# A change to a kernel

A Trainium2 kernel in raw Bass. Each change is traced through the code before it is run; then its result is given, and at the end why.

## The inputs

From the reference program:

~~~python
kernel_name = 'mk_seq_postln_d2_jaxref_r8_01b096'
~~~

The reference program's inputs, by name, type and shape:

~~~text
L0_attn_hidden: float32 [2, 1024, 128]
L0_attn_Wk: float32 [128, 128]
L0_attn_Wv: float32 [128, 128]
L0_attn_Wr: float32 [128, 128]
L0_attn_Wo: float32 [128, 128]
L0_attn_time_decay: float32 [128]
L0_attn_time_first: float32 [128]
L0_attn_time_mix_key: float32 [128]
L0_attn_time_mix_value: float32 [128]
L0_attn_time_mix_receptance: float32 [128]
L0_ffn_kernel: bfloat16 [128, 128]
L0_ffn_input_scale: float32 [1]
L0_ffn_kernel_scale: float32 [1]
L0_ffn_bias: bfloat16 [128]
L1_attn_W_in: float32 [512, 128]
L1_attn_conv_w: float32 [256, 4]
L1_attn_conv_b: float32 [256]
L1_attn_k_ssm: float32 [256, 512]
L1_attn_D_skip: float32 [256]
L1_attn_W_out: float32 [128, 256]
L1_ffn_w_r1: float32 [128, 32]
L1_ffn_b_r1: float32 [32]
L1_ffn_w_r2: float32 [32, 8]
L1_ffn_b_r2: float32 [8]
L1_ffn_w_h1: float32 [128, 32]
L1_ffn_b_h1: float32 [32]
L1_ffn_w_h2: float32 [32, 1]
L1_ffn_b_h2: float32 [1]
L1_ffn_expert_w1: float32 [8, 256, 64]
L1_ffn_expert_b1: float32 [8, 64]
L1_ffn_expert_w2: float32 [8, 64, 384]
L1_ffn_expert_b2: float32 [8, 384]
L1_ffn_w_s1: float32 [256, 64]
L1_ffn_b_s1: float32 [64]
L1_ffn_w_s2: float32 [64, 384]
L1_ffn_b_s2: float32 [384]
L1_ffn_shared_weight: float32 []
L1_ffn_w_f1: float32 [128, 256]
L1_ffn_b_f1: float32 [256]
L1_ffn_w_f2: float32 [256, 128]
L1_ffn_b_f2: float32 [128]
L1_ffn_integration_weight: float32 [128]
L1_ffn_mu: float32 [128]
~~~

## The kernel

This version passes the check below. Parts that the changes do not touch are left out, as marked.

~~~python
from contextlib import ExitStack
import numpy as np
import concourse.bass as bass
from concourse import mybir
ALU = mybir.AluOpType
ACT = mybir.ActivationFunctionType
F32 = mybir.dt.float32
BF16 = mybir.dt.bfloat16
U32 = mybir.dt.uint32
P = 128
BATCH = 2
SEQ = 1024
WIN = 256
CHUNKS = SEQ // WIN
TOK = BATCH * WIN
TILES = TOK // P
HALVES = WIN // P
INNER = 256
CC = INNER // P
TAPS = 4
KLEN = 512
EXPERTS = 8
HID = 64
PAIRS = EXPERTS * HID // P
CTRL = 3 * P
# ... lines 26 to 29 left out
BETA, GATE, ALPHA = 1, 2, 0
JOBS = ((0, 0), (0, 1), (1, 0), (2, 0), (1, 1), (3, 0), (2, 1), (3, 1))
NJ = len(JOBS)
TAIL = ("f1a", "f1b", "h1", "f2", "halt")
SLOTS = 3
# ... lines 35 to 40 stand in the diff
V_ALL = 20
W_K, W_V, W_R, W_O = 0, P, 2 * P, 3 * P
W_A = 4 * P
W_IN, W_OUT = 0, 2 * INNER
W_B = W_OUT + CC * P
# ... lines 46 to 57 left out
C_ID, C_FWD = 0, P
C_INV = C_FWD + HALVES * 2 * WIN
C_EG = C_INV + 4 * WIN
C_E24 = C_EG + PAIRS
C_RANK = C_E24 + 1
C_PM = C_RANK + EXPERTS
C_PM3 = C_PM + 3
# ... lines 65 to 67 left out
def constants():
    c = np.zeros((P, C_ALL), np.float32)
    c[:, C_ID:C_ID + P] = np.eye(P)
    t = np.arange(WIN)
    freqs = np.concatenate([np.arange(0, WIN, 2), np.arange(1, WIN, 2)])
    angle = np.pi * np.outer(2 * freqs + 1, t).astype(np.float64) / (2 * WIN)
    fwd = np.concatenate([np.cos(angle), -np.sin(angle)]).T
    inv = np.concatenate([np.cos(angle), -np.sin(angle)]) / WIN
    c[:, C_FWD:C_INV] = fwd.reshape(HALVES, P, 2 * WIN).transpose(1, 0, 2).reshape(P, -1)
    c[:, C_INV:C_EG] = inv.reshape(4, P, WIN).transpose(1, 0, 2).reshape(P, -1)
# ... lines 78 to 80 left out
    c[:, C_RANK:C_PM] = EXPERTS - np.arange(EXPERTS)
    for part in range(3):
        c[part * EXPERTS:(part + 1) * EXPERTS, C_PM + part] = 1.0
# ... lines 84 to 87 left out
class Steps:
    def __init__(self, eng, sem):
        self.eng, self.sem, self.base, self.n = eng, sem, 0, 0
    def chunk(self, c, per):
        self.base, self.n, self.per = c * per, 0, per
    def go(self, ins):
        ins.then_inc(self.sem, 1)
        self.n += 1
    def wait(self):
        self.eng.wait_ge(self.sem, self.base + self.n)
    def link(self, ins):
        self.go(ins)
        self.wait()
    def end(self):
        assert self.n == self.per, (self.n, self.per)
def variance(dve, steps, y, scratch, var_ready):
    stats, mv, ve, rstd = scratch
    tiles = y.shape[1]
    for j in range(tiles):
        steps.go(dve.bn_stats(stats[:, j, :], y[:, j, :]))
    steps.wait()
    steps.go(dve.memset(ve[:, :], EPS))
    for j in range(tiles):
        steps.go(dve.bn_aggr(mv[:, j, :], stats[:, j, :]))
    steps.wait()
    dve.tensor_tensor(ve[:, :], mv[:, :, 1], ve[:, :], ALU.add).then_inc(var_ready, 1)
def normalise(dve, steps, y, dst, scratch, ready):
    stats, mv, ve, rstd = scratch
    tiles = y.shape[1]
    for j in range(tiles):
        ins = dve.tensor_scalar(dst[:, j, :], y[:, j, :], mv[:, j, 0:1], rstd[:, j:j + 1], ALU.subtract, ALU.mult)
        if j < tiles - 1:
            steps.go(ins)
    ins.then_inc(ready, 1)
def after(eng, sem, count):
    if not isinstance(count, int) or count > 0:
        eng.wait_ge(sem, count)
def two_layers(nc, x_tok, x_feat, vecs, bias8, rows, bcast, biasE, w_a, w_b, k_time, d_skip, w_c, w64, w32, const, consts, out):
    ds = bass.ds
    with ExitStack() as keep:
        def sb(name, shape, dt=F32, stack=keep):
            return stack.enter_context(nc.sbuf_tensor(name, shape, dt))
        def ps(name, shape, dt=F32, stack=keep):
            return stack.enter_context(nc.psum_tensor(name, shape, dt))
        def sem(name):
            return keep.enter_context(nc.semaphore(name))
        PIECES = BATCH + CC
        def project_piece(pe, dst, n):
            if n < BATCH:
                for h in range(HALVES):
                    at = dst[:, h * INNER:(h + 1) * INNER]
# ... lines 139 to 154 left out
        ident = cst[:, C_ID:C_ID + P]
        ones3 = cstb[0:3, S_ONE:S_ALL]
        neghalf = sb("neghalf", [P, TILES])
        rowsplit = sb("rowsplit", [3, R_ALL], BF16)
        be2split = sb("be2split", [3 * EXPERTS, CTRL], BF16)
# ... lines 160 to 162 left out
        wout = sb("wout", [P, CC * P])
        wc = sb("wc", [P, W_C])
        xall = sb("xall", [P, CHUNKS * TILES, P])
# ... lines 166 to 168 left out
        SPN = BATCH * INNER
        abc = sb("abc", [P, 3, 2, 2, SPN])
        tt = sb("tt", [P, 2, SPN])
        ys = sb("ys", [P, CC, TOK])
        normB = [sb(f"{n}B", [P, TILES, w] if w > 1 else [P, TILES]) for n, w in (("stats", 6), ("mv", 2), ("ve", 1), ("rstd", 1))]
# ... lines 174 to 177 left out
        gate_done = sem("gate_done")
# ... lines 179 to 184 left out
        bsteps = Steps(None, b_steps)
        def forward_half(pe, c, e, banks):
            after(pe, prod_done, 2 * c + e)
            for ri in range(2):
                for kh in range(HALVES):
                    ins = pe.matmul(banks[ri][:, :].rearrange("p (b c) -> p b c", b=BATCH), cst[:, C_FWD + kh * 2 * WIN + (2 * ri + e) * P:][:, 0:P],
                                    xtm[:, c, kh:kh + HALVES + 1:HALVES, :], start=(kh == 0), stop=(kh == HALVES - 1))
            ins.then_inc(fwd_done, 1)
        def inverse_half(pe, c, cc, dst):
            pe.wait_ge(Z_ready, 4 * (c + 1))
            z = abc[:, max(c - 1, 0) % 3, :, :, :]
            for b in range(BATCH):
                for e in range(2):
                    for ri in range(2):
                        at = ri if c == 0 else 1 - ri
                        ins = pe.matmul(dst[:, b * WIN:(b + 1) * WIN], z[:, e, at, b * INNER + cc * P:b * INNER + (cc + 1) * P],
                                        cst[:, C_INV + (2 * ri + e) * WIN:][:, 0:WIN], start=(e == 0 and ri == 0), stop=(e == 1 and ri == 1))
            ins.then_inc(inv_done, 1)
        def project_block(pe, c, dst):
            pe.wait_ge(gate_done, CC * (c + 1))
            for j in range(TILES):
                for cc in range(CC):
                    ins = pe.matmul(dst[:, j * P:(j + 1) * P], ys[:, cc, j * P:(j + 1) * P], wout[:, cc * P:(cc + 1) * P],
                                    start=(cc == 0), stop=(cc == CC - 1))
            ins.then_inc(out_done, 1)
        def products(dve, c, e, banks):
            s = bsteps
            s.eng = dve
            wide = lambda a: a.rearrange("p (b c) -> p b c", b=BATCH)
            both = lambda a: a.rearrange("p r (b c) -> p r b c", b=BATCH)
            taps = lambda d, ri: spec[:, e, ri, d, :].unsqueeze(1).to_broadcast([P, BATCH, INNER])
            taps2 = lambda d: spec[:, e, :, d, :].unsqueeze(2).to_broadcast([P, 2, BATCH, INNER])
            x2 = lambda a: a.unsqueeze(1).to_broadcast([P, 2, BATCH, INNER])
# ... lines 218 to 220 left out
            if c == 0:
                s.go(dve.tensor_tensor(both(now), x2(xr), taps2(0), ALU.mult))
# ... lines 223 to 225 left out
            s.go(dve.tensor_tensor(wide(tt[:, 0, :]), xi, taps(0, 1), ALU.mult))
            if c < CHUNKS - 1:
# ... lines 228 to 236 left out
            else:
                s.go(dve.tensor_tensor(now[:, 0, :], now[:, 0, :], tt[:, 0, :], ALU.subtract))
# ... lines 239 to 243 left out
            if c < CHUNKS - 1:
                s.go(dve.tensor_tensor(both(late), x2(xr), taps2(1), ALU.mult))
                s.go(dve.tensor_tensor(wide(tt[:, 0, :]), xi, taps(1, 1), ALU.mult))
# ... lines 247 to 249 left out
                s.go(dve.tensor_tensor(late[:, 0, :], late[:, 0, :], tt[:, 0, :], ALU.subtract))
                s.go(dve.tensor_tensor(late[:, 1, :], late[:, 1, :], tt[:, 1, :], ALU.add))
# ... lines 252 to 254 left out
        def residual(dve, c, src):
            at = xall[:, c * TILES:(c + 1) * TILES, :].rearrange("p j d -> p (j d)")
            dve.wait_ge(out_done, c + 1)
            dve.tensor_tensor(at, src[:, :], at, ALU.add).then_inc(res_read, 1)
        def long_norm(dve, c):
            bsteps.eng = dve
            at = xall[:, c * TILES:(c + 1) * TILES, :]
            dve.wait_ge(res_read, c + 1)
            variance(dve, bsteps, at, normB, b_var)
            dve.wait_ge(b_rstd, c + 1)
            normalise(dve, bsteps, at, at, normB, x3_ready)
        consts_in = sem("consts_in")
        a_in = sem("a_in")
        b_in = sem("b_in")
        c_in = sem("c_in")
        with ExitStack() as st:
            hT = wc[:, 0:BATCH * (1 + SEQ)].rearrange("p (b t) -> p b t", b=BATCH)
            h2T = sb("h2T", [P, BATCH, TAPS - 1 + SEQ], F32, st)
            h2w = sb("h2w", [P, BATCH, TAPS - 1 + WIN], F32, st)
# ... lines 274 to 287 stand in the diff
            kt = wc[:, BATCH * (1 + SEQ):BATCH * (1 + SEQ) + KLEN // P * INNER].rearrange("p (k c) -> p k c", c=INNER)
            dskip = sb("dskip", [1, INNER], F32, st)
            q32 = sb("q32", [P, TOK], F32, st)
            qm = sb("qm", [P, TOK], F32, st)
            kf = sb("kf", [P, 2, P], F32, st)
            mx = sb("mx", [P, BATCH, 1 + SEQ], F32, st)
            num = sb("num", [P, BATCH, 1 + SEQ], F32, st)
            den = sb("den", [P, BATCH, 1 + SEQ], F32, st)
# ... lines 296 to 311 stand in the diff
            y1b = sb("y1b", [P, TILES, P], BF16, st)
            y2b = sb("y2b", [P, TILES, P], BF16, st)
            psk, psv, psr, pso, pst, psf, pst2, psp = [ps(f"bankA{i}", [P, 512], F32, st) for i in range(8)]
            def round_fp8(steps, src, dst, tmp, r):
                eng = steps.eng
                steps.link(eng.tensor_scalar(tmp.bitcast(U32), src.bitcast(U32), 0x7F800000, None, ALU.bitwise_and))
                steps.link(eng.tensor_scalar(tmp, tmp, 2.0 ** -6, 1.5 * 2.0 ** 20, ALU.max, ALU.mult))
                steps.link(eng.tensor_tensor(src, src, tmp, ALU.add))
                steps.link(eng.tensor_tensor(src, src, tmp, ALU.subtract))
                over = float(np.float32(3.4028234e38) / np.float32(464.0))
                r(eng.tensor_scalar(dst, src, over, 1.0 / over, ALU.mult, ALU.mult))
# ... lines 323 to 329 stand in the diff
            spec_kept = sem("spec_kept")
            decay_exp = sem("decay_exp")
# ... lines 332 to 337 stand in the diff
            kv_copied = sem("kv_copied")
            mx_ready = sem("mx_ready")
            decay_expo = sem("decay_expo")
            key_expo = sem("key_expo")
            dif_ready = sem("dif_ready")
            relu_ready = sem("relu_ready")
            exp_state = sem("exp_state")
            exp_out = sem("exp_out")
            scans_done = sem("scans_done")
            rwkv_ready = sem("rwkv_ready")
            wo_done = sem("wo_done")
            var1, var2 = sem("a_var1"), sem("a_var2")
            rstd1, rstd2 = sem("a_rstd1"), sem("a_rstd2")
            x1_ready = sem("x1_ready")
# ... lines 352 to 357 left out
            x2_ready = sem("x2_ready")
# ... lines 359 to 364 left out
            late_split = sem("late_split")
            block = st.enter_context(nc.Block())
            def pair(ap2):
                return ap2.rearrange("p (b t) -> p b t", b=BATCH)
            def flat(ap3):
                return ap3.rearrange("p j d -> p (j d)")
            cur = lambda a, c: a[:, :, ds(c * WIN + 1, WIN)]
            prev = lambda a, c: a[:, :, ds(c * WIN, WIN)]
            def valid(c):
                return not isinstance(c, int) or 0 <= c < CHUNKS
            def turns(eng, one, ahead=0):
                for c in range(CHUNKS + 3):
                    one(c)
            @block.sync
            def _(sp):
                sp.dma_start(vec[:, :], vecs).then_inc(vec_in, 16)
                sp.dma_start(wa[:, :], w_a).then_inc(vec_in, 16)
                sp.dma_start(k8[:, :], bias8[0:P, :]).then_inc(q_in, 16)
                sp.dma_start(kbias[:, :], bias8[P:P + 1, :].rearrange("a n -> (a n)").partition_broadcast(P)).then_inc(q_in, 16)
# ... lines 384 to 398 stand in the diff
            def _(act):
                act.dma_start(hT[:, :, 1:1 + WIN], x_feat[:, :, 0:WIN]).then_inc(first_in, 16)
                act.dma_start(cstb[:, :], consts).then_inc(consts_in, 16)
                act.dma_start(rowf[:, :], rows.partition_broadcast(3)).then_inc(consts_in, 16)
                for part in range(3):
                    act.dma_start(bef[part * EXPERTS:(part + 1) * EXPERTS, :], biasE).then_inc(consts_in, 16)
                act.dma_start(kt[:, :, :], k_time.rearrange("(b p) c -> p b c", p=P)).then_inc(b_in, 16)
                act.dma_start(dskip[:, :], d_skip).then_inc(b_in, 16)
                act.dma_start(wb[:, :], w_b[:, 0:W_OUT]).then_inc(b_in, 16)
                act.dma_start(cst[:, :], const).then_inc(consts_in, 16)
                act.wait_ge(vec_in, 2 * 16)
                act.activation(der[:, DTD:DTD + 1], vec[:, V_TD:V_TD + 1], ACT.Exp).then_inc(decay_exp, 1)
                def pieces(c, some):
                    if valid(c):
# ... lines 413 to 418 stand in the diff
                        after(act, piece_done, (c - 3) * PIECES)
                        act.activation(h2w[:, :, :], h2T[:, :, ds((c - 3) * WIN, TAPS - 1 + WIN)], ACT.Copy).then_inc(window_placed, 1)
                    if valid(c):
                        act.wait_ge(kvr_done, c + 1)
                        after(act, rwkv_ready, c)
                        act.activation(ksb[:, :], psk[:, :], ACT.Copy)
                        act.activation(vsb[:, :], psv[:, :], ACT.Copy)
                        act.activation(thr[:, :], psr[:, :], ACT.Tanh, scale=0.5).then_inc(kv_copied, 1)
                    if valid(c - 2):
                        act.wait_ge(lin_done, c - 1)
# ... lines 429 to 441 stand in the diff
                        act.activation(xbf[:, :], pst[:, :], ACT.Copy).then_inc(xbf_ready, 1)
                        act.wait_ge(xbf_ready, c)
                        act.activation(q32[:, :], xbf[:, :], ACT.Identity, scale=der[:, DRI:DRI + 1]).then_inc(xs_ready, 1)
                    pieces(c - 3, (1, 2))
                    if valid(c - 2):
                        act.wait_ge(x2_turned, c - 1)
                        act.activation(h2T[:, :, ds((c - 2) * WIN + TAPS - 1, WIN)], pair(pst2[:, :]), ACT.Copy).then_inc(h2_kept, 1)
                    pieces(c - 3, (3,))
                    if isinstance(c, int) and c < 2:
# ... lines 451 to 455 left out
            def _(pe):
                def project(c):
                    if valid(c):
                        after(pe, kv_copied, c)
                        if isinstance(c, int) and c == 1:
                            pe.wait_ge(a_in, 16)
                        for q, dst in enumerate((psk, psv, psr)):
                            pe.matmul(dst[:, :], wmix[:, 0, q, :], cur(hT, c), start=True, stop=False)
                            ins = pe.matmul(dst[:, :], wmix[:, 1, q, :], prev(hT, c), start=False, stop=True)
                        ins.then_inc(kvr_done, 1)
                def pieces(c, some):
                    if valid(c):
                        for n in some:
                            if n == 0:
                                pe.wait_ge(window_placed, c + 1)
                                pe.wait_ge(bias_split, 1)
                                pe.wait_ge(spec_kept, 4)
                            after(pe, piece_kept, c * PIECES + n)
# ... lines 474 to 488 stand in the diff
                        pe.wait_ge(x1_ready, c)
# ... lines 490 to 495 stand in the diff
                        after(pe, h2_kept, c - 2)
                        for j in range(TILES):
                            ins = pe.transpose(pst2[:, j * P:(j + 1) * P], xall[:, (c - 2) * TILES + j, :], ident)
                        ins.then_inc(x2_turned, 1)
                    pieces(c - 3, (3,))
                    if c == CHUNKS - 1:
                        pe.wait_ge(kv_copied, CHUNKS)
                        pe.wait_ge(piece_kept, BATCH)
# ... lines 504 to 513 stand in the diff
                            pe.wait_ge(taps_ready, 1)
                        for m in (2 * c, 2 * c + 1):
                            after(pe, spec_kept, m)
                            for kh in range(HALVES):
                                ins = pe.matmul(psp[:, :].rearrange("p (d c) -> p d c", d=2), cst[:, C_FWD + kh * 2 * WIN + m * P:][:, 0:P],
                                                kt[:, kh:kh + 3:2, :], start=(kh == 0), stop=(kh == HALVES - 1))
                            ins.then_inc(spec_done, 1)
                pe.wait_ge(first_in, 16)
                pe.wait_ge(columns_set, 1)
                pe.wait_ge(weights_mixed, 6)
                project(0)
                turns(pe, one, ahead=1)
            @block.gpsimd
# ... lines 527 to 548 stand in the diff
                dve.wait_ge(vec_in, 2 * 16)
                s.link(dve.tensor_scalar(der[:, DOM:DOM + 3], vec[:, V_MIX:V_MIX + 3], -1.0, 1.0, ALU.mult, ALU.add))
# ... lines 551 to 556 stand in the diff
                s.go(dve.reciprocal(der[:, DRI:DRI + 2], bcs[:, B_SIN:B_SIN + 2]))
                s.link(dve.tensor_tensor(der[:, DSS:DSS + 1], bcs[:, B_SIN:B_SIN + 1], bcs[:, B_SK:B_SK + 1], ALU.mult))
                s.link(dve.tensor_scalar(kf[:, 0, :], k8[:, :], der[:, DRK:DRK + 1], None, ALU.mult))
                round_fp8(s, kf[:, 0, :], kq[:, :], kf[:, 1, :], s.link)
                dve.wait_ge(b_in, 3 * 16)
                dve.tensor_tensor(kt[0:1, 0, :], kt[0:1, 0, :], dskip[:, :], ALU.add).then_inc(taps_ready, 1)
                for tap in range(TAPS):
                    s.go(dve.tensor_tensor(wconv[:, tap, :], wb[:, W_IN:W_IN + INNER],
                                           bconv[:, tap * INNER:(tap + 1) * INNER], ALU.mult))
                def split(src, dst, pm, ready):
                    n, width = src.shape
                    for part in range(3):
                        s.link(dve.tensor_copy(parts[0:n, part, 0:width], src))
                        if part < 2:
                            s.link(dve.tensor_tensor(src, src, parts[0:n, part, 0:width], ALU.subtract))
                    s.link(dve.tensor_scalar(dst, parts[0:n, 0, 0:width], cst[0:n, pm:pm + 1], None, ALU.mult))
                    s.link(dve.scalar_tensor_tensor(dst, parts[0:n, 1, 0:width], cst[0:n, pm + 1:pm + 2], dst, ALU.mult, ALU.add))
                    dve.scalar_tensor_tensor(dst, parts[0:n, 2, 0:width], cst[0:n, pm + 2:pm + 3], dst, ALU.mult, ALU.add).then_inc(ready, 1)
                rec, mid, end = Steps(dve, rec_steps), Steps(dve, mid_steps), Steps(dve, end_steps)
                def maxima(c):
                    dve.wait_ge(kv_copied, c + 1)
                    for b in range(BATCH):
                        dve.tensor_tensor_scan(mx[:, b, ds(c * WIN + 1, WIN)], der[:, DTD:DTD + 1].to_broadcast([P, WIN]),
                                               ksb[:, b * WIN:(b + 1) * WIN], mx[:, b, ds(c * WIN, 1)], ALU.add, ALU.max).then_inc(mx_ready, 1)
                    dve.wait_ge(mx_ready, BATCH * (c + 1))
                    dve.scalar_tensor_tensor(pair(expo[:, 0, :]), prev(mx, c), der[:, DTD:DTD + 1], cur(mx, c), ALU.add, ALU.subtract).then_inc(decay_expo, 1)
                    dve.tensor_tensor(pair(expo[:, 1, :]), pair(ksb[:, :]), cur(mx, c), ALU.subtract).then_inc(key_expo, 1)
                    dve.scalar_tensor_tensor(pair(dif[:, :]), pair(ksb[:, :]), vec[:, V_TF:V_TF + 1], prev(mx, c), ALU.add, ALU.subtract).then_inc(dif_ready, 1)
                def scans(c):
                    dve.wait_ge(exp_state, c + 1)
                    rec.chunk(c, REC)
                    rec.link(dve.tensor_tensor(e2v[:, :], expo[:, 1, :], vsb[:, :], ALU.mult))
                    for b in range(BATCH):
                        for state, add in ((num, e2v[:, b * WIN:(b + 1) * WIN]), (den, expo[:, 1, b * WIN:(b + 1) * WIN])):
                            dve.tensor_tensor_scan(state[:, b, ds(c * WIN + 1, WIN)], expo[:, 0, b * WIN:(b + 1) * WIN],
                                                   add, state[:, b, ds(c * WIN, 1)], ALU.mult, ALU.add).then_inc(scans_done, 1)
# ... lines 593 to 639 stand in the diff
                        dve.wait_ge(xs_ready, c)
                        round_fp8(mid, q32[:, :], xq[:, :], qm[:, :], lambda ins: ins.then_inc(xq_ready, 1))
                        mid.end()
                    if c == CHUNKS:
# ... lines 644 to 649 stand in the diff
                        residual(dve, 0, psv)
                        long_norm(dve, 0)
                dve.wait_ge(columns_set, 2)
                turns(dve, one)
        TSW, SW, HSW, NSW, BH2 = range(5)
        with ExitStack() as s2:
            buf = lambda name, shape, dt=F32: s2.enter_context(nc.sbuf_tensor(name, shape, dt))
            twice = lambda name, shape, dt=F32: [buf(f"{name}{p}", shape, dt) for p in range(2)]
            scal = buf("scal", [P, 5])
            half = buf("half", [P, CTRL // P])
# ... lines 660 to 662 left out
            cpair = buf("cpair", [P, 2, LIVE, TOK])
            ohT = buf("ohT", [3 * EXPERTS, 2, 2, TOK], BF16)
            g1 = buf("g1", [RHID, TOK])
# ... lines 666 to 672 left out
            h = buf("h", [P, PAIRS, TOK])
            hsh = buf("hsh", [P, TOK])
            hm = [buf(f"hm{i}", [P, PAIRS, TOK]) for i in range(3)]
            sps = twice("sps", [P, SLOTS, TOK])
            gts = twice("gts", [P, SLOTS, TOK])
            al = buf("al", [P, SLOTS, TOK])
            base = buf("base", [P, TOK])
            xn = buf("xn", [P, TOK])
            hf = buf("hf", [P, 2, TOK])
            hh = buf("hh", [RHID, TOK])
            f2e = buf("f2e", [P, TOK])
            hl = buf("hl", [P, TOK])
            normC = [buf(f"{n}C", [P, TILES, w] if w > 1 else [P, TILES]) for n, w in (("stats", 6), ("mv", 2), ("ve", 1), ("rstd", 1))]
# ... lines 686 to 692 left out
            S = {n: sem("m_" + n) for n in (
                "scal_set sw_tanh ident_cast picked gap_ready tg_ready full kept hm_ready sp_ready xn_ready posted "
                "refined y_turned c_var c_rstd out_ready out_sent oh_ready steps").split()}
# ... lines 696 to 827 left out
            def _(sp):
                for j, (c, rnd) in enumerate(JOBS):
                    if rnd == 0:
                        continue
                    sp.wait_ge(S["out_ready"], rounds_done(j) + 1)
                    for b in range(BATCH):
                        sp.dma_start(out[b, c * WIN:(c + 1) * WIN, :].rearrange("(h p) d -> p h d", p=P),
                                     xall[:, c * TILES + b * HALVES:c * TILES + (b + 1) * HALVES, :]).then_inc(S["out_sent"], 16)
                sp.wait_ge(S["out_sent"], CHUNKS * BATCH * 16)
            @block.gpsimd
            def _(pool):
                def pow_long(c):
                    pool.wait_ge(b_var, c + 1)
                    pool.tensor_tensor(normB[3][:, :], normB[2][:, :], neghalf[:, :], ALU.pow).then_inc(b_rstd, 1)
                def pow_last(k):
                    pool.wait_ge(S["c_var"], k + 1)
                    pool.tensor_tensor(normC[3][:, :], normC[2][:, :], neghalf[:, :], ALU.pow).then_inc(S["c_rstd"], 1)
# ... lines 845 to 851 left out
            def _(pe):
                turned_back = [0]
                inverses = [1]
                def bank(n):
                    after(pe, S["kept"], n - RING)
                    return ring[n % RING]
                def turn(c):
                    dst = bank(N["turn", c])
                    pe.wait_ge(x3_ready, c + 1)
                    for q in range(TILES):
                        ins = pe.transpose(dst[:, q * P:(q + 1) * P], xall[:, c * TILES + q, :], ident)
# ... lines 863 to 867 left out
                def logits(c):
                    dst = bank(N["logits", c])
                    pe.wait_ge(S["kept"], N["route", c])
                    for q in range(TILES):
                        at = dst[:, q * EXPERTS:(q + 1) * EXPERTS]
                        pe.matmul(at, g1[:, q * P:(q + 1) * P], w32s[:, 0:EXPERTS], start=True, stop=False)
                        ins = pe.matmul(at, ones3, rowsplit[:, R_R2:R_ALL], start=False, stop=True)
                    ins.then_inc(S["full"], 1)
                def spread(c):
# ... lines 877 to 884 left out
                    for q in range(TILES):
                        ins = pe.matmul(dst[:, q * P:(q + 1) * P], tg[c % 2][:, q:q + 1].to_broadcast([P, P]), ident, start=True, stop=True)
                    ins.then_inc(S["full"], 1)
                def hidden(j, e):
# ... lines 889 to 891 left out
                    at = W_S1 if e == 0 else W_E1 + (e - 1) * P
                    more = P if e == 0 else EXPERTS * HID
                    dst = bank(N["hid", j, e])
                    ins = pe.matmul(dst[:, :], wc[:, at:at + P], x3T(c) if rnd == 0 else xs(c), start=True, stop=(rnd == 0))
                    if rnd == 1:
                        ins = pe.matmul(dst[:, :], wc[:, at + more:at + more + P], vs(c), start=False, stop=True)
                    ins.then_inc(S["full"], 1)
                def control(j, slot, part):
# ... lines 900 to 905 left out
                    else:
                        pe.wait_ge(S["oh_ready"], c + 1)
                        pe.matmul(dst[:, :], be2split[:, part * P:(part + 1) * P], ohT[:, slot - 1, c % 2, :], start=True, stop=False)
                        pe.wait_ge(S["hm_ready"], (2 * j + slot) * PAIRS)
                        for g in range(PAIRS):
                            at = W_E2 + g * CTRL + part * P
                            ins = pe.matmul(dst[:, :], wc[:, at:at + P], hm[(2 * j + slot - 1) % 3][:, g, :], start=False, stop=(g == PAIRS - 1))
# ... lines 913 to 932 left out
                def inverse(c, cc):
# ... lines 934 to 936 left out
                    else:
                        pe.wait_ge(gate_done, CC * c)
                        after(pe, S["out_ready"], turned_back[0])
                    inverse_half(pe, c, cc, Yb[cc])
                def project_out(c):
                    project_block(pe, c, Yb[0])
                def turn_back(j):
                    pe.wait_ge(S["refined"], j + 1)
                    pe.wait_ge(gate_done, CC * inverses[0])
                    after(pe, S["out_ready"], turned_back[0])
                    turned_back[0] += 1
# ... lines 948 to 954 stand in the diff
            def _(act):
                def bank(n):
                    act.wait_ge(S["full"], n)
                    return ring[n % RING]
# ... lines 959 to 961 left out
                def route_hidden(c):
                    src = bank(N["route", c])
                    act.activation(g1[:, :], src[0:RHID, :], ACT.Gelu, bias=vec[0:RHID, V_BR1:V_BR1 + 1]).then_inc(S["kept"], 1)
                def logits(c):
                    src = bank(N["logits", c])
                    after(act, S["picked"], c)
                    act.activation(lg[:, :, :].rearrange("p j e -> p (j e)"), src[:, 0:TILES * EXPERTS], ACT.Copy).then_inc(S["kept"], 1)
                def spread(c):
                    act.wait_ge(S["gap_ready"], c + 1)
                    act.activation(tg[c % 2][:, :], gap[c % 2][:, :], ACT.Tanh, scale=0.5).then_inc(S["tg_ready"], 1)
# ... lines 972 to 978 left out
                    act.activation(cpair[:, 0, c % LIVE, :], src[:, :], ACT.Identity, scale=scal[:, HSW:HSW + 1], bias=scal[:, HSW:HSW + 1])
                    act.activation(cpair[:, 1, c % LIVE, :], src[:, :], ACT.Identity, scale=scal[:, NSW:NSW + 1], bias=scal[:, HSW:HSW + 1]).then_inc(S["kept"], 1)
                def hidden(j, e):
                    src = bank(N["hid", j, e])
                    if e == 0:
                        if j > 0:
                            act.wait_ge(S["full"], last_of(j - 1, 0))
                        act.activation(hsh[:, :], src[:, :], ACT.Gelu, bias=vec[:, V_BS1:V_BS1 + 1]).then_inc(S["kept"], 1)
                    else:
                        if e == 1:
                            after(act, S["hm_ready"], 2 * PAIRS * j)
                        act.activation(h[:, e - 1, :], src[:, :], ACT.Gelu, bias=vec[:, V_BE1 + e - 1:V_BE1 + e]).then_inc(S["kept"], 1)
                def control(j, slot, part):
                    p = j % 2
                    if (slot, part) == (1, BETA):
                        after(act, S["posted"], j - 1)
                    if (slot, part) == (1, ALPHA):
                        after(act, S["posted"], earlier(j, 1))
                    src = bank(N["ctl", j, slot, part])
                    if part == BETA:
                        act.activation(sps[p][:, slot, :], src[:, :], ACT.Identity, bias=vec[:, V_BS2 + 1:V_BS2 + 2] if slot == 0 else 0.0).then_inc(S["kept"], 1)
# ... lines 1000 to 1005 left out
                    act.activation(dst[:, slot, :], src[:, :], ACT.Tanh, scale=0.5, bias=half[:, part:part + 1] if slot == 0 else 0.0).then_inc(S["kept"], 1)
                def tail(j, what):
                    src = bank(N["tail", j, what])
                    if what in ("f1a", "f1b"):
                        q = int(what == "f1b")
                        act.activation(hf[:, q, :], src[:, :], ACT.Gelu, bias=vec[:, V_BF1 + q:V_BF1 + q + 1]).then_inc(S["kept"], 1)
                    elif what == "h1":
                        act.activation(hh[:, :], src[0:RHID, :], ACT.Gelu, bias=vec[0:RHID, V_BH1:V_BH1 + 1]).then_inc(S["kept"], 1)
                    elif what == "f2":
                        after(act, S["refined"], j)
                        act.activation(f2e[:, :], src[:, :], ACT.Identity, scale=iwh[:, 0:1], bias=iwh[:, 1:2]).then_inc(S["kept"], 1)
                    else:
                        act.activation(hl[:, :], src[:, :], ACT.Tanh, scale=0.5, bias=scal[:, BH2:BH2 + 1]).then_inc(S["kept"], 1)
                skip = lambda *key: None
                act.activation(scal[:, TSW:TSW + 1], bcs[:, B_SW:B_SW + 1], ACT.Tanh, scale=0.5).then_inc(S["sw_tanh"], 1)
# ... lines 1021 to 1023 left out
            def _(dve):
                s = Steps(dve, S["steps"])
                def pick(c):
                    dve.wait_ge(S["kept"], N["logits", c])
                    for q in range(TILES):
                        s.go(dve.max(top[:, q, :], lg[:, q, :]))
# ... lines 1030 to 1033 left out
                    s.go(dve.tensor_tensor(won[:, 0, :, :], lg[:, :, :], every(top[:, :, 0]), ALU.is_equal))
# ... lines 1035 to 1056 left out
                def post(j):
                    c, rnd = JOBS[j]
                    sp, gp = sps[j % 2], gts[j % 2]
# ... lines 1060 to 1065 left out
                    if rnd == 0:
# ... lines 1067 to 1077 left out
                        dve.scalar_tensor_tensor(vs(c), x, mu, sp[:, 0, :], ALU.subtract, ALU.mult, reverse0=True).then_inc(S["posted"], 1)
                    else:
# ... lines 1080 to 1092 left out
                        dve.scalar_tensor_tensor(xn[:, :], sp[:, 0, :], 0.5 * DT, x, ALU.mult, ALU.add).then_inc(S["xn_ready"], 1)
# ... lines 1094 to 1110 left out
                dve.tensor_copy(identb[:, :], ident).then_inc(S["ident_cast"], 1)
# ... lines 1112 to 1182 left out
def layouts(i):
# ... lines 1184 to 1196 left out
    w_b = np.concatenate([f["m_W_in"].T, f["m_W_out"].T.reshape(CC, P, P).transpose(1, 0, 2).reshape(P, -1)], 1)
# ... lines 1198 to 1223 left out
~~~

## The check

Each version is built for the chip and then run in the instruction-level simulator with its race detector on. The run must end, and the outputs must be finite and agree with the reference within bounds. A version can fail by a data race, a semaphore race, a deadlock, NaN or inf, wrong values, a read of memory that it has not written, or a refusal by the build. The simulator fills memory that was never written with NaN and refuses most reads of bytes that still belong to an earlier tile.

## Change 1, to the kernel above

~~~diff
--- before.py
+++ after.py
@@ -35,6 +35,7 @@
 RHID = 32
 EPS = 1e-5
 DT = 0.1
+RATIO_TOP = 60.0
 LN2 = float(np.log(2.0))
 V_TD, V_TF, V_MIX, V_BF1, V_BE1, V_BS1, V_BR1, V_BH1 = 0, 1, 2, 5, 7, 11, 12, 13
 V_MU, V_IW, V_BS2, V_BF2 = 14, 15, 16, 19
@@ -274,14 +275,13 @@
             wb = sb("wb", [P, W_OUT], F32, st)
             wconv = sb("wconv", [P, TAPS, INNER], F32, st)
             bconv = sb("bconv", [P, TAPS * INNER], F32, st)
-            xtok = sb("xtok", [P, CHUNKS * TILES, P], F32, st)
             wa = sb("wa", [P, W_A], F32, st)
             wmix = sb("wmix", [P, 2, 3, P], F32, st)
             kq = sb("kq", [P, P], BF16, st)
             kbias = sb("kbias", [P, P], BF16, st)
             k8 = sb("k8", [P, P], BF16, st)
             der = sb("der", [P, 8], F32, st)
-            DTD, DOM, DRI, DRK, DSS = 0, 1, 4, 5, 6
+            DTD, DOM, DRI, DRK, DSS, DTOP = 0, 1, 4, 5, 6, 7
             rowf = sb("rowf", [3, R_ALL], F32, st)
             bef = sb("bef", [3 * EXPERTS, CTRL], F32, st)
             parts = sb("parts", [3 * EXPERTS, 3, max(R_ALL, CTRL)], BF16, st)
@@ -296,16 +296,15 @@
             ksb = sb("ksb", [P, TOK], F32, st)
             vsb = sb("vsb", [P, TOK], F32, st)
             thr = sb("thr", [P, TOK], F32, st)
-            expo = sb("expo", [P, 4, TOK], F32, st)
+            expo = sb("expo", [P, 3, TOK], F32, st)
             e2v = sb("e2v", [P, TOK], F32, st)
             dif = sb("dif", [P, TOK], F32, st)
-            dn, tb = e2v, dif
+            dn = e2v
             rwkv = sb("rwkv", [P, TOK], F32, st)
             ta = rwkv
-            y1 = sb("y1", [P, TILES, P], F32, st)
             x1 = sb("x1", [P, TILES, P], F32, st)
             y2 = sb("y2", [P, TILES, P], F32, st)
-            norms = [[sb(f"{n}A{k}", [P, TILES, w] if w > 1 else [P, TILES], F32, st) for n, w in (("stats", 6), ("mv", 2), ("ve", 1), ("rstd", 1))]
+            norms = [[sb(f"{n}A{k}", [P, TILES, w] if w > 1 else [P, TILES], F32, st) for n, w in (("stats", 6), ("mv", 2), ("ve", 1), ("rstd", 1), ("shift", 1))]
                      for k in range(2)]
             xbf = sb("xbf", [P, TOK], BF16, st)
             xq = sb("xq", [P, TOK], BF16, st)
@@ -323,7 +322,7 @@
             vec_in = sem("vec_in")
             first_in = sem("first_in")
             q_in = sem("q_in")
-            tok_in = sem("tok_in")
+            y2_ready = sem("y2_ready")
             setup = sem("a_setup_steps")
             taps_ready = sem("taps_ready")
             spec_done = sem("spec_done")
@@ -332,6 +331,7 @@
             weights_mixed = sem("weights_mixed")
             columns_set = sem("columns_set")
             rec_steps = sem("a_recurrence_steps")
+            power_steps = sem("a_power_steps")
             mid_steps = sem("a_middle_steps")
             end_steps = sem("a_end_steps")
             kvr_done = sem("kvr_done")
@@ -384,15 +384,11 @@
                 sp.dma_start(bcs[:, :], bcast[0:B_ALL].partition_broadcast(P)).then_inc(q_in, 16)
                 sp.dma_start(bconv[:, :], bcast[B_ALL:B_ALL + TAPS * INNER].partition_broadcast(P)).then_inc(q_in, 16)
                 sp.dma_start(hT[:, :, 1 + WIN:1 + SEQ], x_feat[:, :, WIN:SEQ]).then_inc(a_in, 16)
-                for b in range(BATCH):
-                    for half in range(HALVES):
-                        sp.dma_start(xtok[:, b * HALVES + half:CHUNKS * TILES:TILES, :],
-                                     x_tok[b].rearrange("(c h p) d -> h p c d", h=HALVES, p=P)[half]).then_inc(tok_in, 16)
                 sp.dma_start(wrh[:, :], w_c[:, 0:W_RH]).then_inc(c_in, 16)
                 sp.dma_start(ws2[:, :], w64).then_inc(c_in, 16)
                 sp.dma_start(w32s[:, :], w32).then_inc(c_in, 16)
-                sp.dma_start(wout[:, :], w_b[:, W_OUT:W_B]).then_inc(tok_in, 16)
-                sp.wait_ge(kvr_done, CHUNKS)
+                sp.dma_start(wout[:, :], w_b[:, W_OUT:W_B]).then_inc(c_in, 16)
+                sp.wait_ge(wo_done, CHUNKS)
                 sp.wait_ge(spec_done, 4)
                 sp.dma_start(wc[:, :], w_c[:, W_RH:W_RH + W_C]).then_inc(c_in, 16)
             @block.scalar
@@ -413,6 +409,11 @@
                         for n in some:
                             act.wait_ge(piece_done, c * PIECES + n + 1)
                             keep_piece(act, psp[:, :], c, n).then_inc(piece_kept, 1)
+                def scaled(y, dst, scratch, ready):
+                    stats, mv, ve, rstd, shift = scratch
+                    for j in range(TILES):
+                        ins = act.activation(dst[:, j, :], y[:, j, :], ACT.Identity, scale=rstd[:, j:j + 1], bias=shift[:, j:j + 1])
+                    ins.then_inc(ready, 1)
                 def one(c):
                     if valid(c - 3):
                         act.wait_ge(h2_kept, c - 2)
@@ -429,13 +430,19 @@
                         act.activation(flat(y1b[:, :, :]), psf[:, :], ACT.Identity, scale=der[:, DSS:DSS + 1]).then_inc(y1b_ready, 1)
                     if valid(c):
                         act.wait_ge(dif_ready, c + 1)
-                        act.activation(expo[:, 2, :], dif[:, :], ACT.Relu)
-                        act.activation(expo[:, 3, :], dif[:, :], ACT.Relu, scale=-1.0).then_inc(relu_ready, 1)
+                        act.activation(expo[:, 2, :], dif[:, :], ACT.Relu, scale=-1.0, bias=der[:, DTOP:DTOP + 1]).then_inc(relu_ready, 1)
                         act.wait_ge(decay_expo, c + 1)
                         act.wait_ge(key_expo, c + 1)
                         act.activation(expo[:, 0:2, :], expo[:, 0:2, :], ACT.Exp).then_inc(exp_state, 1)
                         act.wait_ge(relu_ready, c + 1)
-                        act.activation(expo[:, 2:4, :], expo[:, 2:4, :], ACT.Exp, scale=-1.0).then_inc(exp_out, 1)
+                        act.activation(expo[:, 2, :], expo[:, 2, :], ACT.Exp, scale=-1.0, bias=der[:, DTOP:DTOP + 1]).then_inc(exp_out, 1)
+                    if valid(c - 1):
+                        act.wait_ge(rstd1, c)
+                        after(act, y2_ready, c - 1)
+                        scaled(pso[:, :].rearrange("p (j d) -> p j d", j=TILES), x1, norms[0], x1_ready)
+                    if valid(c - 2):
+                        act.wait_ge(rstd2, c - 1)
+                        scaled(y2, xall[:, (c - 2) * TILES:(c - 1) * TILES, :], norms[1], x2_ready)
                     pieces(c - 3, (0,))
                     if valid(c - 1):
                         act.wait_ge(x1_turned, c)
@@ -474,15 +481,23 @@
                             project_piece(pe, psp[:, :], n).then_inc(piece_done, 1)
                 def one(c):
                     if valid(c - 1):
+                        if c == 1:
+                            pe.wait_ge(weights_mixed, 7)
                         pe.wait_ge(rwkv_ready, c)
+                        after(pe, x1_ready, c - 1)
                         for j in range(TILES):
-                            ins = pe.matmul(pso[:, j * P:(j + 1) * P], rwkv[:, j * P:(j + 1) * P], wa[:, W_O:W_O + P], start=True, stop=True)
+                            at = (c - 1) * WIN + 1 + j % HALVES * P
+                            pe.matmul(pso[:, j * P:(j + 1) * P], hT[:, j // HALVES, at:at + P], ident, start=True, stop=False)
+                            ins = pe.matmul(pso[:, j * P:(j + 1) * P], rwkv[:, j * P:(j + 1) * P], wa[:, W_O:W_O + P], start=False, stop=True)
                         ins.then_inc(wo_done, 1)
                     if valid(c - 2):
                         pe.wait_ge(xq_ready, c - 1)
                         for j in range(TILES):
                             ins = pe.matmul(psf[:, j * P:(j + 1) * P], xq[:, j * P:(j + 1) * P], kq[:, :], start=True, stop=True)
                         ins.then_inc(lin_done, 1)
+                    if c == CHUNKS + 2:
+                        inverse_half(pe, 0, 0, psr)
+                        inverse_half(pe, 0, 1, psf)
                     pieces(c - 3, (0,))
                     project(c + 1)
                     if valid(c - 1):
@@ -490,6 +505,8 @@
                         for j in range(TILES):
                             ins = pe.transpose(pst[:, j * P:(j + 1) * P], x1[:, j, :], ident)
                         ins.then_inc(x1_turned, 1)
+                    if c == CHUNKS + 2:
+                        project_block(pe, 0, psv)
                     pieces(c - 3, (1, 2))
                     if valid(c - 2):
                         pe.wait_ge(x2_ready, c - 1)
@@ -504,10 +521,6 @@
                         forward_half(pe, 0, 0, (psk, psv))
                     if c == CHUNKS:
                         forward_half(pe, 0, 1, (psk, psv))
-                    if c == CHUNKS + 2:
-                        inverse_half(pe, 0, 0, psr)
-                        inverse_half(pe, 0, 1, psf)
-                        project_block(pe, 0, psv)
                     if c < 2:
                         if c == 0:
                             pe.wait_ge(consts_in, 6 * 16)
@@ -527,22 +540,31 @@
             def _(pool):
                 pool.memset(hT[:, :, 0:1], 0.0).then_inc(columns_set, 1)
                 pool.memset(neghalf[:, :], -0.5)
+                pool.memset(der[:, DTOP:DTOP + 1], RATIO_TOP)
                 pool.memset(mx[:, :, 0:1], -1e38)
                 pool.memset(num[:, :, 0:1], 0.0)
                 pool.memset(den[:, :, 0:1], 0.0)
                 pool.memset(h2T[:, :, 0:TAPS - 1], 0.0).then_inc(columns_set, 1)
                 pool.wait_ge(columns_set, 2)
+                def factors(scratch, ready):
+                    stats, mv, ve, rstd, shift = scratch
+                    power.go(pool.tensor_scalar(shift[:, :], mv[:, :, 0], -1.0, None, ALU.mult))
+                    power.link(pool.tensor_tensor(rstd[:, :], ve[:, :], neghalf[:, :], ALU.pow))
+                    pool.tensor_tensor(shift[:, :], shift[:, :], rstd[:, :], ALU.mult).then_inc(ready, 1)
                 def one(c):
                     if valid(c - 1):
                         pool.wait_ge(var1, c)
-                        pool.tensor_tensor(norms[0][3][:, :], norms[0][2][:, :], neghalf[:, :], ALU.pow).then_inc(rstd1, 1)
+                        after(pool, x1_ready, c - 1)
+                        factors(norms[0], rstd1)
                     if valid(c - 2):
                         pool.wait_ge(var2, c - 1)
-                        pool.tensor_tensor(norms[1][3][:, :], norms[1][2][:, :], neghalf[:, :], ALU.pow).then_inc(rstd2, 1)
+                        after(pool, x2_ready, c - 2)
+                        factors(norms[1], rstd2)
+                power = Steps(pool, power_steps)
                 turns(pool, one)
                 pool.wait_ge(b_var, 1)
                 pool.tensor_tensor(normB[3][:, :], normB[2][:, :], neghalf[:, :], ALU.pow).then_inc(b_rstd, 1)
-            REC, MID, END = 8, 17, 14
+            REC, MID, END = 6, 13, 10
             @block.vector
             def _(dve):
                 s = Steps(dve, setup)
@@ -551,6 +573,7 @@
                 for q in range(3):
                     for k, scale in enumerate((vec[:, V_MIX + q:V_MIX + q + 1], der[:, DOM + q:DOM + q + 1])):
                         dve.tensor_scalar(wmix[:, k, q, :], wa[:, q * P:(q + 1) * P], scale, None, ALU.mult).then_inc(weights_mixed, 1)
+                dve.tensor_scalar(wa[:, W_O:W_O + P], wa[:, W_O:W_O + P], 0.5, None, ALU.mult).then_inc(weights_mixed, 1)
                 dve.wait_ge(decay_exp, 1)
                 s.go(dve.tensor_scalar(der[:, DTD:DTD + 1], der[:, DTD:DTD + 1], -1.0, None, ALU.mult))
                 dve.wait_ge(q_in, 4 * 16)
@@ -593,47 +616,37 @@
                 def output(c):
                     dve.wait_ge(exp_out, c + 1)
                     dve.wait_ge(scans_done, 2 * BATCH * (c + 1))
-                    rec.go(dve.tensor_tensor(pair(dn[:, :]), pair(expo[:, 2, :]), prev(den, c), ALU.mult))
-                    rec.go(dve.tensor_tensor(tb[:, :], expo[:, 3, :], vsb[:, :], ALU.mult))
                     after(dve, wo_done, c)
-                    rec.link(dve.tensor_tensor(pair(ta[:, :]), pair(expo[:, 2, :]), prev(num, c), ALU.mult))
-                    rec.link(dve.tensor_tensor(dn[:, :], dn[:, :], expo[:, 3, :], ALU.add))
+                    rec.go(dve.tensor_tensor(pair(dn[:, :]), pair(expo[:, 2, :]), prev(den, c), ALU.add))
+                    rec.link(dve.tensor_tensor(ta[:, :], expo[:, 2, :], vsb[:, :], ALU.mult))
                     rec.go(dve.reciprocal(dn[:, :], dn[:, :]))
-                    rec.link(dve.tensor_tensor(ta[:, :], ta[:, :], tb[:, :], ALU.add))
+                    rec.link(dve.tensor_tensor(pair(ta[:, :]), pair(ta[:, :]), prev(num, c), ALU.add))
                     rec.link(dve.scalar_tensor_tensor(dn[:, :], thr[:, :], 1.0, dn[:, :], ALU.add, ALU.mult))
                     dve.tensor_tensor(rwkv[:, :], ta[:, :], dn[:, :], ALU.mult).then_inc(rwkv_ready, 1)
                     rec.end()
                 def one(c):
                     if valid(c):
                         maxima(c)
-                    if isinstance(c, int) and c == 0:
+                    if isinstance(c, int) and c == 1:
                         dve.wait_ge(consts_in, 6 * 16)
-                        split(bef[:, :], be2split[:, :], C_PM, late_split)
-                    if isinstance(c, int) and c == 1:
                         split(rowf[:, :], rowsplit[:, :], C_PM3, bias_split)
                     if valid(c - 1):
-                        if isinstance(c, int) and c == 1:
-                            dve.wait_ge(tok_in, 5 * 16)
                         mid.chunk(c - 1, MID)
                         dve.wait_ge(wo_done, c)
-                        mid.link(dve.scalar_tensor_tensor(flat(y1[:, :, :]), pso[:, :], 0.5,
-                                                          flat(xtok[:, ds((c - 1) * TILES, TILES), :]), ALU.mult, ALU.add))
-                        variance(dve, mid, y1, norms[0], var1)
+                        after(dve, rstd1, c - 1)
+                        variance(dve, mid, pso[:, :].rearrange("p (j d) -> p j d", j=TILES), norms[0][0:4], var1)
                     if valid(c - 2):
                         end.chunk(c - 2, END)
                         dve.wait_ge(y1b_ready, c - 1)
                         end.link(dve.tensor_tensor(y2b[:, :, :], y1b[:, :, :], kbias[:, :].unsqueeze(1).to_broadcast([P, TILES, P]), ALU.add))
-                        end.link(dve.tensor_tensor(y2[:, :, :], x1[:, :, :], y2b[:, :, :], ALU.add))
-                        variance(dve, end, y2, norms[1], var2)
+                        after(dve, x2_ready, c - 2)
+                        dve.wait_ge(x1_ready, c - 1)
+                        dve.tensor_tensor(y2[:, :, :], x1[:, :, :], y2b[:, :, :], ALU.add).then_inc(y2_ready, 1)
+                        dve.wait_ge(y2_ready, c - 1)
+                        variance(dve, end, y2, norms[1][0:4], var2)
+                        end.end()
                     if valid(c):
                         scans(c)
-                    if valid(c - 1):
-                        dve.wait_ge(rstd1, c)
-                        normalise(dve, mid, y1, x1, norms[0], x1_ready)
-                    if valid(c - 2):
-                        dve.wait_ge(rstd2, c - 1)
-                        normalise(dve, end, y2, xall[:, (c - 2) * TILES:(c - 1) * TILES, :], norms[1], x2_ready)
-                        end.end()
                     if valid(c):
                         output(c)
                     if valid(c - 1):
@@ -644,6 +657,7 @@
                         products(dve, 0, 0, (psk, psv))
                     if c == CHUNKS + 1:
                         products(dve, 0, 1, (psk, psv))
+                        split(bef[:, :], be2split[:, :], C_PM, late_split)
                     if c == CHUNKS + 2:
                         gate(dve, 0, 0, psr)
                         gate(dve, 0, 1, psf)
@@ -948,7 +962,7 @@
                     for q in range(TILES):
                         ins = pe.transpose(Yb[1][:, q * P:(q + 1) * P], base[:, q * P:(q + 1) * P], ident)
                     ins.then_inc(S["y_turned"], 1)
-                pe.wait_ge(c_in, 4 * 16)
+                pe.wait_ge(c_in, 5 * 16)
                 pe.wait_ge(S["ident_cast"], 1)
                 order(turn, route_hidden, logits, spread, hidden, control, tail, forward, inverse, project_out, turn_back)
             @block.scalar
~~~

### Trace

1. Hunks in order.
- Adds RATIO_TOP. Drops `xtok`. Adds `der` column 7 (DTOP).
- `expo` goes from 4 to 3 slices. `tb` and `y1` are dropped. A `shift` tile joins each norm scratch.
- Semaphore `tok_in` goes, `y2_ready` and `power_steps` come.
- SP: the four xtok loads are removed, the `wout` load now increments `c_in`, and the wait before the `wc` load becomes `wo_done`.
- ACT: `scaled` writes x1 and xall, and a single clipped exponent replaces two.
- PE: residual x is added through `ident` into `pso`. `inverse_half` and `project_block` move earlier at c = 6.
- Pool: DTOP memset and `factors`. REC, MID, END become 6, 13, 10.
- DVE: W_O is halved, `output` is rewritten, variance reads `pso`, y2 has its own semaphore, and `split(bef)` moves to c = 5.
- Block 2: PE waits for `c_in` 5*16.

2. Is the new ratio the same mathematics? `Relu` of -dif+60, then `Exp` of -r+60, gives exp(min(dif, 60)). The old quotient (e2*num + e3*v)/(e2*den + e3), divided by e2, is (num + exp(dif)*v)/(den + exp(dif)). At token 0, mx is -1e38, so r = 0 and the ratio is about 1.1e26, with den = 0. The reciprocal is about 9e-27, and everything is finite. For later tokens den carries the scaled maximum and is near or above 1, so clipping at 60 changes nothing visible.

3. Counts. REC: scans link 1; output go, link, go, link, link = 5; total 6. MID: variance 4+1+4 = 9, `round_fp8` 4 links = 13. END: 1 link + 9 = 10; the y2 add goes to `y2_ready`. All three match their constants.

4. Who writes DTOP before ACT reads it? Pool's memset stands before the second `columns_set` increment. DVE runs `dve.wait_ge(columns_set, 2)` before `turns`, and ACT reads it after `dif_ready`, which DVE posts. That chain holds on completion.

5. Residual through PE. `at = (c - 1) * WIN + 1 + j % HALVES * P`: for c=1, j=0..3 the starts are 1, 129, 1, 129 with b = 0, 0, 1, 1; for c=4 they are 769 and 897, ending at 1025 = 1+SEQ. The product with ident is x, token-major. `ident` lies in `cst`, and PE waited for `consts_in` 6*16 at c = 0. Each j opens with start=True and closes before the next one. The Trainium skill's PSUM page says start clears bits of the whole bank, not data, so closed neighbours keep their sums. W_O is halved by DVE, and `pe.wait_ge(weights_mixed, 7)` covers it.

6. Is `pso` reused safely? PE runs `after(pe, x1_ready, c - 1)`. ACT posts x1_ready after rstd1, Pool posts rstd1 after var1, and DVE posts var1 after reading `pso`. For c=2 the need is x1_ready 1. Both readers are behind it, and ACT starts only after DVE's reads, so they do not meet in the bank.

7. Norm scratch. DVE's `after(dve, rstd1, c - 1)` protects mv and ve from Pool reads; `power.link` joins both Pool steps before the final multiply. Pool's `after(pool, x1_ready, c - 1)` protects rstd and shift from ACT. The second norm has x2_ready for both purposes.

8. x1 and y2. ACT overwrites x1 only with y2_ready >= c-1 and with x1_turned already waited for in the previous turn. DVE overwrites y2 after x2_ready c-2, and waits for its own y2_ready before bn_stats. At c=2: x1_ready 1, y2_ready 1; at c=5: x1_ready 4, y2_ready 4. These are consistent.

9. Can the turns deadlock? At c=2, ACT wants rstd1 2, which needs var1 2, wo_done 2, then rwkv_ready 2 from DVE's turn 1 and x1_ready 1 from ACT's turn 1. DVE's y2 waits for x1_ready 1, already posted. ACT's early waits (dif_ready, decay_expo, key_expo) come from `maxima`, first in DVE's turn. No circle appears. At c=6 PE waits for Z_ready from DVE's turn 5 and gate_done from DVE's turn 6, and neither depends on PE's later pieces.

10. Banks at the moved inverse. `psr` was last copied at c = 3, and PE waited for `kv_copied` CHUNKS there. `psf` chunk 3 is read by ACT before y1b_ready, which precedes x2_ready 4, waited for by PE at c = 5. Free.

11. `wc` overwritten by SP. `wo_done` 4 follows the last hT reads; chunk 3's projection is upstream through kvr_done, kv_copied and rwkv_ready. `spec_done` 4 covers kt. Closed.

12. The removed `tok_in` wait. Old: four xtok loads plus the wout load gave 5*16, and DVE waited for `tok_in, 5 * 16` at c = 1; PE inherited that through var1/rstd1/x1_ready. New: `sp.dma_start(wout[:, :], w_b[:, W_OUT:W_B]).then_inc(c_in, 16)`. Who waits for c_in before wout is read? The printed wait is `pe.wait_ge(c_in, 5 * 16)` in the second block.

13. The first read of wout is earlier: `project_block(pe, 0, psv)` at c = 6 of the first block, with `wout[:, cc * P:(cc + 1) * P]` as moving operand. Its printed body waits only for `gate_done`, 2. gate_done comes from DVE, downstream of inverse, Z_ready and products; none of the printed lines on that path waits for c_in. `gate` is left out, but it is unchanged. An unchanged c_in wait was written for four loads, so at most 64; with five loads adding up to 80, 64 would not prove wout landed.

14. Does SP issue order supply the edge? SP issues wout before `sp.wait_ge(wo_done, CHUNKS)`, but signals nothing to PE afterwards except DMA increments on c_in. The skill's DMA page states that the completion semaphore is the ordering available and that queue placement is no substitute. Other SP loads completing (a_in, q_in) prove nothing about wout. In time the load has probably landed, so values would probably be right, but nothing orders write and read.

15. Remaining: `split(bef)` at c = 5 uses `parts` in DVE order, with consts_in already awaited at c = 1; be2split is printed as read only in block 2. Whether the left-out parts wait on late_split is not visible.

16. Weighing: arithmetic, counts and the slot handshakes close. The one break is the DMA write of `wout` against PE's read in the first block, unordered on every schedule. A race detector is expected to report that pair, before any question of values arises.

Verdict before the run: it fails with a data race (chance of passing: 6 in 100).

### Result

The version failed with a data race.

~~~text
RaceCondition: Single-core race (core 0)
READ(wout) without proper synchronization with prior op WRITE(wout) that updates c_in to 64, but this READ only waited on c_in >= 0. The prior op is SDMA packets on HWDGE queue of SP (qSPDynamicHW) engines 0,1,2,3,4,5,6,7,8,9,10,11,12,13,14,15 (#10 on engine 0).
Prior Instruction I-62 :  SP DMACopy out=[dt.float32@wout_set:[[256, 128], [1, 256]]] in=[dt.float32@in_w_b_set+512:[[768, 128], [1, 256]]] queue=qSPDynamicHW mode=Copy oob_is_err=True cce_op=AluOpType.bypass single_packet=False ant_dge_precooked=True  update:S[c_in]+=16
Current Instruction I-532 :  PE Matmult wait:S[gate_done]>=2 out=[dt.float32@bankA1_set:[[512, 128], [1, 128]]] in=[dt.float32@wout_set:[[256, 128], [1, 128]], dt.float32@ys_set:[[1024, 128], [1, 128]]] start_tensor_calc=True stop_tensor_calc=False tile_size=(128, 128) tile_position=(0, 0) 
~~~

## Trying a fix

Step 13 found it: I-532's wait gate_done>=2 leaves c_in at >= 0, so I-62's write of `wout`, bringing c_in to 64, is unordered. PE needs c_in's full 80 before the first `project_block`; 64 could race with the `wc` load's increments.

~~~diff
--- before.py
+++ after.py
@@ -507,4 +507,5 @@
                         ins.then_inc(x1_turned, 1)
                     if c == CHUNKS + 2:
+                        pe.wait_ge(c_in, 5 * 16)
                         project_block(pe, 0, psv)
                     pieces(c - 3, (1, 2))
~~~

The wait counts all five loads on c_in, so `wout` has landed and no later increment can race with it. The `wc` load needs only wo_done 4 and spec_done 4, posted in earlier PE turns, so no circle arises. The later wait for 80 in the second block is already met. The remaining risk is a fault after this read, in the left-out parts around `gate` or `late_split`, that the first one hid. Chance of passing: 88 in 100.

The patched version passed the check.

The pass confirms the missing edge and shows no second fault behind it; the patched version was not run on a chip. The patch cures the fault but adds more order than `wout` needs: `project_block` now also waits for the `wrh`, `ws2`, `w32s` and `wc` loads. Another place to mend is the load itself: a semaphore of its own, with PE waiting for its 16 before `project_block`, would order `wout` alone, and the `c_in` wait in the second block would go back to `4 * 16`.

## Why change 1 failed

The deciding rule, from the Trainium skill's DMA page, is that only the full completion count shows that the data landed; queue placement does not. Before the change, `dve.wait_ge(tok_in, 5 * 16)` counted `wout` with the four xtok loads, and PE inherited that edge through x1_ready.

On a chip the failing version is exposed too. The load is issued early and has likely landed by c = 6, but nothing guarantees it (not run).

The trace in hindsight. Steps 12 and 13 decided it: the lost `tok_in, 5 * 16` wait and a first read of `wout` behind `gate_done` 2 alone. Step 14 correctly refused SP issue order as an edge. The counts 6, 13 and 10 in step 3 recount correctly, as do the hT starts 1, 129, 769 and 897 in step 5. Steps 9 and 13 lean on the left-out body of `gate`; step 13 said so. The patched version's pass settles, in the simulator and for the inputs run, the doubts on deadlock, banks, the clipped ratio and the moved `split(bef)`, since it keeps all of those lines.

To carry over. When a change deletes loads together with the wait that counted them, list every other load on that semaphore. For each, find a wait whose count cannot be reached before that load is complete, on the reading engine or on one that it waits for, and see that it precedes the first read, including reads in an earlier block than the new wait.
